# Reordering of the pair pipeline's slot table (projection, output-bias, feature turn and expert steps), with the bias add moved to follow a later expert

A Trainium2 kernel in raw Bass, reviewed for correctness before it was run.

## The reference

~~~python
import numpy as np
import jax
import jax.numpy as jnp
def _softmax(x, axis=-1):
    return jax.nn.softmax(x, axis=axis)
def _gelu(x):
    return jax.nn.gelu(x, approximate=True)
def _silu(x):
    return jax.nn.silu(x)
def _sigmoid(x):
    return jax.nn.sigmoid(x)
def _layernorm(x, axis=-1, eps=1e-05):
    m = jnp.mean(x, axis=axis, keepdims=True)
    v = jnp.var(x, axis=axis, keepdims=True)
    return (x - m) / jnp.sqrt(v + eps)
def _scatter_add(tgt, idx, src, axis=0):
    return tgt.at[idx].add(src)
def _segment_sum(src, seg, n):
    return jax.ops.segment_sum(src, seg, n)
kernel_name = 'mk_gps_d1_gnn_r8_4f7cbd'
def setup_inputs(seed: int=0):
    np.random.seed(seed)
    _w = jnp.asarray
    def _rec_inputs():
        import jax
        import jax.numpy as jnp
        _gk = jax.random.key(seed)
        x = -8.776e-05 + 1 * jax.random.normal(jax.random.fold_in(_gk, 1), (6250, 256), jnp.float32)
        src = jax.random.randint(jax.random.fold_in(_gk, 2), (100000,), 0, 6250, jnp.int32)
        dst = jax.random.randint(jax.random.fold_in(_gk, 3), (100000,), 0, 6250, jnp.int32)
        _o = jnp.argsort(dst, stable=True)
        src = src[_o]
        dst = dst[_o]
        edge_type_16 = jax.random.randint(jax.random.fold_in(_gk, 12), (100000,), 0, 16, jnp.int32)
        edge_weight1 = jax.random.uniform(jax.random.fold_in(_gk, 13), (100000, 1), jnp.float32, 0.0, 0.999998)
        return (x, src, dst, edge_type_16, edge_weight1)
    x, src, dst, edge_type_16, edge_weight1 = _rec_inputs()
    def _L0_gnn_setup():
        import jax, jax.numpy as jnp
        import numpy as np
        N_NODES = 2500
        N_EDGES = 40000
        NUM_RELS = 16
        IN_FEAT = 256
        OUT_FEAT = 256
        key = jax.random.key(seed)
        k_h, k_w, k_n, k_s, k_d, k_r = jax.random.split(key, 6)
        h = jax.random.normal(k_h, (N_NODES, IN_FEAT), dtype=jnp.float32)
        weight = jax.random.normal(k_w, (NUM_RELS, IN_FEAT, OUT_FEAT), dtype=jnp.float32)
        norm = jax.random.uniform(k_n, (N_EDGES, 1), dtype=jnp.float32)
        src = jax.random.randint(k_s, (N_EDGES,), 0, N_NODES, dtype=jnp.int32)
        dst = jax.random.randint(k_d, (N_EDGES,), 0, N_NODES, dtype=jnp.int32)
        rel_type = jax.random.randint(k_r, (N_EDGES,), 0, NUM_RELS, dtype=jnp.int32)
        return {'h': h, 'weight': weight, 'norm': norm, 'src': src, 'dst': dst, 'rel_type': rel_type}
    _L0_gnn_all = _L0_gnn_setup()
    _L0_gnn_in = {k: v for k, v in _L0_gnn_all.items() if k in ('weight',)}
    del _L0_gnn_all
    def _L0_mix_setup():
        import jax, jax.numpy as jnp
        import numpy as np
        B, N, C, H = (8, 2048, 256, 8)
        D = C // H
        GH = C // 4
        key = jax.random.key(seed)
        ks = jax.random.split(key, 6)
        s = 0.02
        return {'x': jax.random.normal(ks[0], (B, N, C), dtype=jnp.float32), 'Wqkv': jax.random.normal(ks[1], (C, 3 * C), dtype=jnp.float32) * s, 'Wproj': jax.random.normal(ks[2], (C, C), dtype=jnp.float32) * s, 'bproj': jnp.zeros((C,), dtype=jnp.float32), 'ln_g': jnp.ones((C,), dtype=jnp.float32), 'ln_b': jnp.zeros((C,), dtype=jnp.float32), 'Wg1': jax.random.normal(ks[3], (C, GH), dtype=jnp.float32) * s, 'bg1': jnp.zeros((GH,), dtype=jnp.float32), 'Wg2': jax.random.normal(ks[4], (GH, C), dtype=jnp.float32) * s, 'bg2': jnp.zeros((C,), dtype=jnp.float32)}
    _L0_mix_all = _L0_mix_setup()
    _L0_mix_in = {k: v for k, v in _L0_mix_all.items() if k in ('Wqkv', 'Wproj', 'bproj', 'ln_g', 'ln_b', 'Wg1', 'bg1', 'Wg2', 'bg2')}
    del _L0_mix_all
    def _L0_ffn_setup():
        import jax, jax.numpy as jnp
        import numpy as np
        NUM_EXPERTS = 8
        TOP_K = 2
        B, S, D = (8, 1024, 256)
        def _moe(tokens, router_w, w1, b1, w2, b2):
            N = tokens.shape[0]
            E = router_w.shape[0]
            logits = tokens.astype(jnp.float32) @ router_w.astype(jnp.float32).T
            probs = jax.nn.softmax(logits, axis=-1)
            rw, re = jax.lax.top_k(probs, TOP_K)
            if TOP_K > 1:
                rw = rw / jnp.maximum(rw.sum(-1, keepdims=True), 1e-12)
            rw = rw.astype(tokens.dtype)
            combine = jnp.zeros((N, E), tokens.dtype).at[jnp.arange(N)[:, None], re].set(rw)
            out = tokens
            for e in range(E):
                h = jax.nn.gelu(tokens @ w1[e] + b1[e], approximate=False)
                y = h @ w2[e] + b2[e]
                out = out + combine[:, e:e + 1] * y
            return out
        key = jax.random.key(seed)
        ks = jax.random.split(key, 4)
        scale = 1.0 / np.sqrt(D).astype(np.float32)
        return {'input_embeddings': jax.random.normal(ks[0], (B, S, D), jnp.float32), 'router_w': jax.random.normal(ks[1], (NUM_EXPERTS, D), jnp.float32) * scale, 'w1': jax.random.normal(ks[2], (NUM_EXPERTS, D, D), jnp.float32) * scale, 'b1': jnp.zeros((NUM_EXPERTS, D), jnp.float32), 'w2': jax.random.normal(ks[3], (NUM_EXPERTS, D, D), jnp.float32) * scale, 'b2': jnp.zeros((NUM_EXPERTS, D), jnp.float32)}
    _L0_ffn_all = _L0_ffn_setup()
    _L0_ffn_in = {k: v for k, v in _L0_ffn_all.items() if k in ('router_w', 'w1', 'b1', 'w2', 'b2')}
    del _L0_ffn_all
    return {'x': x, 'src': src, 'dst': dst, 'edge_type_16': edge_type_16, 'edge_weight1': edge_weight1, 'L0_gnn_weight': _L0_gnn_in['weight'], 'L0_mix_Wqkv': _L0_mix_in['Wqkv'], 'L0_mix_Wproj': _L0_mix_in['Wproj'], 'L0_mix_bproj': _L0_mix_in['bproj'], 'L0_mix_ln_g': _L0_mix_in['ln_g'], 'L0_mix_ln_b': _L0_mix_in['ln_b'], 'L0_mix_Wg1': _L0_mix_in['Wg1'], 'L0_mix_bg1': _L0_mix_in['bg1'], 'L0_mix_Wg2': _L0_mix_in['Wg2'], 'L0_mix_bg2': _L0_mix_in['bg2'], 'L0_ffn_router_w': _L0_ffn_in['router_w'], 'L0_ffn_w1': _L0_ffn_in['w1'], 'L0_ffn_b1': _L0_ffn_in['b1'], 'L0_ffn_w2': _L0_ffn_in['w2'], 'L0_ffn_b2': _L0_ffn_in['b2']}
def reference(x, src, dst, edge_type_16, edge_weight1, L0_gnn_weight, L0_mix_Wqkv, L0_mix_Wproj, L0_mix_bproj, L0_mix_ln_g, L0_mix_ln_b, L0_mix_Wg1, L0_mix_bg1, L0_mix_Wg2, L0_mix_bg2, L0_ffn_router_w, L0_ffn_w1, L0_ffn_b1, L0_ffn_w2, L0_ffn_b2):
    import jax
    import jax.numpy as jnp
    def _L0_gnn_ref(h, weight, norm, src, dst, rel_type):
        import jax, jax.numpy as jnp
        import numpy as np
        N_NODES = 2500
        N_EDGES = 40000
        NUM_RELS = 16
        IN_FEAT = 256
        OUT_FEAT = 256
        transformed = jnp.einsum('ni,rio->rno', h, weight)
        msg = transformed[rel_type, src] * norm
        out = jax.ops.segment_sum(msg, dst, num_segments=h.shape[0])
        return out
    def _L0_mix_ref(x, Wqkv, Wproj, bproj, ln_g, ln_b, Wg1, bg1, Wg2, bg2):
        import jax, jax.numpy as jnp
        import numpy as np
        B, N, C, H = (8, 2048, 256, 8)
        D = C // H
        GH = C // 4
        b, n, c = x.shape
        h, d = (H, D)
        qkv = (x @ Wqkv).reshape(b, n, 3, h, d)
        q, k, v = (qkv[:, :, 0], qkv[:, :, 1], qkv[:, :, 2])
        k = jax.nn.softmax(k, axis=1)
        context = jnp.einsum('bnhd,bnhv->bhdv', k, v)
        out = jnp.einsum('bnhd,bhdv->bnhv', q, context).reshape(b, n, c)
        mu = jnp.mean(x, axis=-1, keepdims=True)
        var = jnp.var(x, axis=-1, keepdims=True)
        xn = (x - mu) * jax.lax.rsqrt(var + 1e-05) * ln_g + ln_b
        hgate = jax.nn.gelu(xn @ Wg1 + bg1, approximate=False)
        gate = jax.nn.sigmoid(hgate @ Wg2 + bg2)
        return out * gate @ Wproj + bproj
    def _L0_ffn_ref(input_embeddings, router_w, w1, b1, w2, b2):
        import jax, jax.numpy as jnp
        import numpy as np
        NUM_EXPERTS = 8
        TOP_K = 2
        B, S, D = (8, 1024, 256)
        def _moe(tokens, router_w, w1, b1, w2, b2):
            N = tokens.shape[0]
            E = router_w.shape[0]
            logits = tokens.astype(jnp.float32) @ router_w.astype(jnp.float32).T
            probs = jax.nn.softmax(logits, axis=-1)
            rw, re = jax.lax.top_k(probs, TOP_K)
            if TOP_K > 1:
                rw = rw / jnp.maximum(rw.sum(-1, keepdims=True), 1e-12)
            rw = rw.astype(tokens.dtype)
            combine = jnp.zeros((N, E), tokens.dtype).at[jnp.arange(N)[:, None], re].set(rw)
            out = tokens
            for e in range(E):
                h = jax.nn.gelu(tokens @ w1[e] + b1[e], approximate=False)
                y = h @ w2[e] + b2[e]
                out = out + combine[:, e:e + 1] * y
            return out
        b, s, d = input_embeddings.shape
        tokens = input_embeddings.reshape(b * s, d)
        return _moe(tokens, router_w, w1, b1, w2, b2).reshape(b, s, d)
    xn = _layernorm(x, axis=-1)
    x = x + _L0_gnn_ref(xn, L0_gnn_weight, edge_weight1, src, dst, edge_type_16) + _L0_mix_ref(xn[None], L0_mix_Wqkv, L0_mix_Wproj, L0_mix_bproj, L0_mix_ln_g, L0_mix_ln_b, L0_mix_Wg1, L0_mix_bg1, L0_mix_Wg2, L0_mix_bg2)[0]
    x = x + _L0_ffn_ref(_layernorm(x, axis=-1)[None], L0_ffn_router_w, L0_ffn_w1, L0_ffn_b1, L0_ffn_w2, L0_ffn_b2)[0]
    return x
_drawn_inputs = setup_inputs
def setup_inputs(seed=0):
    import zlib
    import numpy as np
    out = dict(_drawn_inputs(seed))
    spreads = {'L0_mix_bproj': (0.0, 0.8),
     'L0_mix_ln_g': (1.0, 0.6),
     'L0_mix_ln_b': (0.0, 0.8),
     'L0_mix_bg1': (0.0, 0.8),
     'L0_mix_bg2': (0.0, 0.8),
     'L0_ffn_b1': (0.0, 0.8),
     'L0_ffn_b2': (0.0, 2.0)}
    factors = {'L0_mix_Wqkv': 8.0,
     'L0_mix_Wproj': 8.0,
     'L0_mix_Wg1': 8.0,
     'L0_mix_Wg2': 8.0,
     'L0_ffn_router_w': 4.879,
     'L0_ffn_w1': 4.852,
     'L0_ffn_w2': 4.367}
    for name, (base, spread) in spreads.items():
        noise = np.random.default_rng([zlib.crc32(name.encode()), seed]).standard_normal(out[name].shape)
        drawn = base * np.exp(spread * noise) if base else spread * noise
        out[name] = jnp.asarray(drawn.astype(out[name].dtype))
    for name, factor in factors.items():
        out[name] = (out[name] * factor).astype(out[name].dtype)
    return out
~~~

## The kernel before

This version passed the check below.

Parts that the change does not touch are left out, as marked.

~~~python
from contextlib import ExitStack
import concourse.bass as bass
from concourse import mybir
ALU = mybir.AluOpType
ACT = mybir.ActivationFunctionType
AX = mybir.AxisListType
F32 = mybir.dt.float32
F32R = mybir.dt.float32r
I32 = mybir.dt.int32
U32 = mybir.dt.uint32
P = 128
EPS = 1e-5
HI, LO = 0, 1
PASSES = ((HI, HI), (LO, HI), (HI, LO))
class Tally:
    def __init__(self, sem):
        self.sem, self.n = sem, 0
    def inc(self, instruction):
        instruction.then_inc(self.sem, 1)
        self.n = self.n + 1
    def link(self, eng, instruction):
        self.inc(instruction)
        eng.wait_ge(self.sem, self.n)
def gps_layer(nc, x, src, dst, rel, norm, Wr, Wqkv, Wproj, bproj, ln_g, ln_b, Wg1, bg1, Wg2, bg2,
              router_w, w1, b1, w2, b2, out):
    N, C = x.shape
    E = src.shape[0]
    R = Wr.shape[0]
    X = router_w.shape[0]
    G = Wg1.shape[1]
    NT = -(-N // P)
    TAIL = N - (NT - 1) * P
    NP = NT // 2
    CC = C // P
    HEAD = C // 8
    NB = P // HEAD
    EPT = 16
    SUP = 4
    ROOTS_SLOT = 7
    CUT = 3
    WIN = P
    STEP = 64
    SHIFT = 4
    TAIL_GROUPS = EPT // SUP + 1
    ER = 99
    EB = 8
    ET = ER * EB
    PAD_DST = -100000
    VW = P + 1
    KVW = C + CC * VW
    WC = 4
    AHEAD = 2 * X
    BEGUN = 1
    FAR = 1 << 19
    SLOTS = 7
    RING = 16
    assert N * EPT == E and NT == 2 * NP + 1 and NT % SLOTS == 0 and CC == 2
    assert -(-E // P) + SHIFT <= (8 * NP + TAIL_GROUPS) * SUP <= ET and 4 * EB * P == RING * C
    table = nc.dram_tensor("table", [NT * P * R, C], F32).ap()
    kv_d = nc.dram_tensor("kv_d", [NT, P, KVW], F32).ap()
    xt_d = nc.dram_tensor("xt_d", [NT, P, 2 * C], F32).ap()
    hg_d = nc.dram_tensor("hg_d", [NT, G, P], F32).ap()
    dsl_d = nc.dram_tensor("dsl_d", [P, ET], F32).ap()
    gnn_d = nc.dram_tensor("gnn_d", [NT * P, C], F32).ap()
    ctx = ExitStack()
    with ctx:
        def sb(name, shape, dt, where=ctx):
            return where.enter_context(nc.sbuf_tensor(name, shape, dt))
        def sem(name):
            return ctx.enter_context(nc.semaphore(name))
# ... lines 71 to 124 left out
        bank = [ctx.enter_context(nc.psum_tensor(f"bank{b}", [P, 512], F32)) for b in range(8)]
# ... lines 126 to 233 left out
        y_mm = sem("y_mm")
        y_add = sem("y_add")
        out_st = sem("out_st")
        dsl_st = sem("dsl_st")
# ... lines 238 to 264 left out
        ALL_ADDS = 3 * NT
# ... lines 266 to 268 left out
        def _(sp):
            sp.wait_ge(cleared, 1)
            for a, v in ((src_r, src), (rel_r, rel), (dst_r, dst), (norm_r, norm.rearrange("e a -> (e a)"))):
                a3 = a.rearrange("p (b e) -> p b e", b=EB)
                first = (ER - SHIFT) * P
                sp.dma_start(a3[SHIFT:ER, 0, :], v[0:first].rearrange("(p e) -> p e", e=P)).then_inc(edges_in, 16)
                mid = first + (EB - 2) * ER * P
                sp.dma_start(a3[:, 1:EB - 1, :], v[first:mid].rearrange("(b p e) -> p b e", p=ER, e=P)).then_inc(edges_in, 16)
# ... lines 277 to 330 left out
            def store_pair(p, nt):
                sp.wait_ge(y_add, 2 * X * p + X * nt + AHEAD)
                if nt == 2:
                    sp.dma_start(out[0:NP * 2 * P].rearrange("(a p) c -> p a c", p=P)[:, bass.ds(2 * p, 2), :],
# ... lines 335 to 489 left out
        def _(act):
# ... lines 491 to 575 left out
            def MSGS(i, s, groups):
                if s >= groups:
                    return
                S = 8 * i + s
# ... lines 580 to 592 left out
            def GATE_HI(p, nt):
                act.wait_ge(og_dve, p + 1)
                act.copy(og[:, HI, :, 0:nt * P], cols2(ogf, nt * P)).then_inc(og_hi, 1)
            def NORM(p, nt):
                act.wait_ge(shift_dve, 2 * p + 2)
                for a in range(nt):
# ... lines 599 to 601 left out
                for a in range(nt):
                    xk = xres[:, bass.ds(2 * p + a, 1), :].rearrange("p a c -> p (a c)")
                    act.activation(xk, xk, ACT.Identity, bias=nmr[:, a:a + 1],
                                   scale=rst1[:, a:a + 1]).then_inc(acc_act, 1)
            def TURN_HI(p, nt):
                act.wait_ge(tt_mm, p + 1)
                act.copy(tt[:, HI, :, 0:nt * P], cols2(bank[5][:], nt * P)).then_inc(tt_hi, 1)
            def WEIGHT(p, nt):
                act.wait_ge(gap_dve, p + 1)
                act.activation(th[:, 0:nt], dlt[:, 0:nt], ACT.Tanh, scale=0.5).then_inc(gap_act, 1)
            def COMBT_ACT(p, nt):
                act.wait_ge(ct_mm, p + 1)
                act.copy(ct[:, 0:nt * P], bank[5][0:X, 0:nt * P]).then_inc(ct_act, 1)
            def LAYER1(p, nt, e):
                T = X * p + e
# ... lines 617 to 626 left out
            def slot_of(i, s, groups, p1, n1, p2, n2):
                if s == 0 and not isinstance(i, int):
                    act.activation(small[0:1, 120:121], small[0:1, 121:122], ACT.Gelu).then_inc(table_kept, 1)
                in_slot(i, s, groups, p1, n1, p2, n2, MSGS=MSGS, GATE_ACT=GATE_ACT, GATE_HI=GATE_HI, NORM=NORM,
                        TURN_HI=TURN_HI, WEIGHT=WEIGHT, COMBT_ACT=COMBT_ACT, LAYER1=LAYER1)
            run(act, slot_of, NP, TAIL_GROUPS)
        @block.vector
        def _(dve):
            ch = Tally(dve_chain)
            dve.sem_inc(y_add, AHEAD)
            dve.sem_inc(h_lo, BEGUN)
            dve.sem_inc(h_act, 2 * BEGUN)
# ... lines 639 to 783 left out
            dve.wait_ge(setup_act, 8)
            dve.scalar_tensor_tensor(out=wqc[:, LO].rearrange("p c n -> p (c n)"), in0=bank[4][:], scalar=0.5,
                                     in1=halves(wqc[:, HI].rearrange("p c n -> p (c n)")), op0=ALU.mult,
                                     op1=ALU.subtract).then_inc(wqc_done, 1)
            dve.wait_ge(dve_chain, FLAG_READY)
            far = dve.value_load(flag[0:1, 0:1], min_val=0, max_val=NT * P * R)
            with dve.If(far > 0):
                dve.wait_ge(far_init, 3)
                dve.wait_ge(far_ld, 16 * (NT + 1))
                fch = Tally(dve_chain)
                with dve.Fori(0, ET) as t:
                    fch.n = ch.n + 3 * t
                    dcol = f_dsl[:, bass.ds(t, 1)]
                    dve.wait_ge(far_idx, t + 1)
                    dve.tensor_copy(f_i[:, 1:2], dcol).then_inc(far_dst, 1)
                    dve.tensor_scalar(f_turn, ones[:], dcol, None, ALU.mult).then_inc(far_turn, 1)
                    dve.wait_ge(far_row, t + 1)
                    fch.link(dve, dve.tensor_scalar(f_same, bank[6][:, 0:P], dcol, None, ALU.is_equal))
                    fch.link(dve, dve.tensor_tensor(f_turn, f_same, f_low, ALU.mult))
                    fch.link(dve, dve.tensor_reduce(f_dup, f_turn, AX.X, ALU.add))
                    dve.scalar_tensor_tensor(out=f_i[:, 2:3], in0=f_dup, scalar=float(FAR), in1=dcol,
                                             op0=ALU.mult, op1=ALU.add).then_inc(far_uniq, 1)
                    dve.wait_ge(far_in, 32 * t + 32)
                    dve.tensor_scalar(stg[:, 3, :], stg[:, 0, :], nrm[:, bass.ds(t, 1)], None,
                                      ALU.mult).then_inc(far_msg, 1)
                    dve.wait_ge(far_mm, t + 1)
                    dve.wait_ge(far_uniq, t + 1)
                    dve.tensor_tensor(stg[:, 2, :], bank[7][:, 0:C], stg[:, 1, :], ALU.add).then_inc(far_sum, 1)
                with dve.Fori(0, NT) as k:
                    dve.wait_ge(far_ld, 16 * k + 16 * (NT + 2))
                    xk = xres[:, bass.ds(k, 1), :]
                    dve.tensor_tensor(xk, xk, stg[:, 3:4, :], ALU.add).then_inc(far_x, 1)
            with dve.Else():
                dve.sem_inc(dve_chain, 3 * ET)
            ch.n = ch.n + 3 * ET
            def SELECT(i, s, groups):
                if s >= groups:
                    return
                S = 8 * i + s
                if s >= 2 or not isinstance(i, int) or i > 0:
                    dve.wait_ge(edge_mm, S - 1)
                dve.tensor_tensor(sel[:, (s % 2) * CUT:(s % 2 + 1) * CUT, :],
                                  edge_window(s // 2 % 2).unsqueeze(1).to_broadcast([P, CUT, P]),
                                  dpr[:, bass.ds(SUP * S, CUT)].unsqueeze(2).to_broadcast([P, CUT, P]),
                                  ALU.is_equal).then_inc(sel_done, 1)
                for j in range(CUT, SUP):
                    dve.tensor_scalar(sel_norm[:, (s % 2) * (SUP - CUT) + j - CUT, :], edge_window(s // 2 % 2),
                                      dpr[:, bass.ds(SUP * S + j, 1)], nrm[:, bass.ds(SUP * S + j, 1)],
                                      ALU.is_equal, ALU.mult).then_inc(sel_done, 1)
            def MSGS(i, s, groups):
                if s >= groups:
                    return
                S = 8 * i + s
                for j in range(CUT):
                    m = (s % 2) * CUT + j
                    dve.wait_ge(msg_hi, CUT * S + j + 1)
                    dve.scalar_tensor_tensor(out=ml[:, m, :], in0=stg[:, (s % 4) * SUP + j, :],
                                             scalar=nrm[:, bass.ds(SUP * S + j, 1)], in1=halves(mh[:, m, :]),
                                             op0=ALU.mult, op1=ALU.subtract).then_inc(msg_lo, 1)
            def adds(i, u):
                dve.wait_ge(edge_mm, 8 * i + min(2 * u + 2, TAIL_GROUPS if isinstance(i, int) and i == NP else 8))
                if not (isinstance(i, int) and i == 0 and u == 0):
                    dve.wait_ge(edge_add, adds_before(i, u))
                for a, b, t in window_parts(u % 2):
                    if isinstance(i, int) and not 0 <= 2 * i + u // 2 + t < NT:
                        continue
                    xk = xres[a:b, bass.ds(2 * i + u // 2 + t, 1), :].rearrange("p a c -> p (a c)")
                    dve.tensor_tensor(xk, bank[u % 2][a:b, 0:C], xk, ALU.add).then_inc(edge_add, 1)
            def WINDOW(i, s, groups):
                if s == 0 and not (isinstance(i, int) and i == 0):
                    adds(i - 1, 3)
                elif 0 < s <= groups:
                    adds(i, (s - 1) // 2)
            def LAST_WINDOW(i, s, groups):
                if groups == s:
                    WINDOW(i, s, groups)
            def cols2(t, n):
                return t.rearrange("p (c n) -> p c n", c=CC)[:, :, 0:n]
            def GATE(p, nt):
                n = nt * P
                dve.wait_ge(gate_act, 2 * p + 2)
                dve.wait_ge(out_mm, p + 1)
                dve.scalar_tensor_tensor(out=cols2(ogf, n), in0=cols2(gate, n), scalar=1.0,
                                         in1=cols2(bank[4][:], n), op0=ALU.add, op1=ALU.mult).then_inc(og_dve, 1)
            def GATE_LOW(p, nt):
                dve.wait_ge(og_hi, p + 1)
                dve.tensor_tensor(og[:, LO, :, 0:nt * P], cols2(ogf, nt * P),
                                  halves(og[:, HI, :, 0:nt * P]), ALU.subtract).then_inc(og_lo, 1)
            def STATS(p, nt):
                xp = xres[:, bass.ds(2 * p, nt), :]
                dve.wait_ge(proj_mm, p + 1)
                dve.wait_ge(edge_add, ALL_ADDS if isinstance(p, int) and p == NP else adds_before(p + 1, 1))
                ch.link(dve, dve.tensor_tensor(xp, bank[4][:].rearrange("p (a c) -> p a c", a=2)[:, 0:nt], xp, ALU.add))
                apart(dve)
                for a in range(nt):
                    ch.inc(dve.bn_stats(stats[:, a, :], xres[:, bass.ds(2 * p + a, 1), :].rearrange("p a c -> p (a c)")))
                dve.wait_ge(dve_chain, ch.n)
                apart(dve)
                for a in range(nt):
                    dve.bn_aggr(mv[:, a, :], stats[:, a, :]).then_inc(var2_ready, 1)
            def SHIFT(p, nt):
                dve.wait_ge(rstd2_ready, p + 1)
                dve.scalar_tensor_tensor(out=nmr[:, 0:nt], in0=mv[:, 0:nt, 0], scalar=-1.0, in1=rstd[:, 0:nt],
                                         op0=ALU.mult, op1=ALU.mult).then_inc(shift_dve, 1)
                dve.tensor_scalar(rst1[:, 0:nt], rstd[:, 0:nt], 1.0, None, ALU.add).then_inc(shift_dve, 1)
            def TURN_LOW(p, nt):
                dve.wait_ge(tt_hi, p + 1)
                dve.tensor_tensor(tt[:, LO, :, 0:nt * P], cols2(bank[5][:], nt * P),
                                  halves(tt[:, HI, :, 0:nt * P]), ALU.subtract).then_inc(tt_lo, 1)
            def TOP(p, nt):
                dve.wait_ge(logit_mm, p + 1)
                ch.link(dve, dve.tensor_copy(lg[:, 0:nt], bank[5][:, 0:nt * X].rearrange("p (a e) -> p a e", a=nt)))
                apart(dve)
                for a in range(nt):
                    ch.inc(dve.max(top[:, a, :], lg[:, a, :]))
                dve.wait_ge(dve_chain, ch.n)
                apart(dve)
                dve.tensor_tensor(dlt[:, 0:nt], top[:, 0:nt, 0], top[:, 0:nt, 1], ALU.subtract).then_inc(gap_dve, 1)
                for a in range(nt):
                    ch.inc(dve.max_index(smallu[:, a, :], top[:, a, :], lg[:, a, :]))
            def COMB(p, nt):
                dve.wait_ge(dve_chain, ch.n)
                ch.inc(dve.tensor_copy(idf[:, 0:nt], smallu[:, 0:nt]))
                dve.wait_ge(gap_act, p + 1)
                ch.inc(dve.tensor_scalar(wa[:, 0:nt], th[:, 0:nt], 0.5, 0.5, ALU.mult, ALU.add))
                ch.inc(dve.tensor_scalar(wb[:, 0:nt], th[:, 0:nt], -0.5, 0.5, ALU.mult, ALU.add))
                dve.wait_ge(dve_chain, ch.n)
                for a in range(nt):
                    ch.inc(dve.tensor_scalar(cb2[:, a, :], iota8[:], idf[:, a, 0:1], wa[:, a:a + 1], ALU.is_equal, ALU.mult))
                    ch.inc(dve.tensor_scalar(lg[:, a, :], iota8[:], idf[:, a, 1:2], wb[:, a:a + 1], ALU.is_equal, ALU.mult))
                dve.wait_ge(dve_chain, ch.n)
                dve.wait_ge(y_add, 2 * X * p + AHEAD)
                dve.tensor_tensor(comb[:, 0:nt], cb2[:, 0:nt], lg[:, 0:nt], ALU.add).then_inc(comb_dve, 1)
            def BIAS2_ADD(p, nt):
                dve.wait_ge(b2_mm, p + 1)
                dve.wait_ge(y_add, 2 * X * p + nt * 5 + AHEAD)
                xp = xres[:, bass.ds(2 * p, nt), :]
                dve.tensor_tensor(xp, bank[4][:].rearrange("p (a c) -> p a c", a=2)[:, 0:nt], xp,
                                  ALU.add).then_inc(b2_add, 1)
            def LOW(p, nt, e):
                n = nt * P
                dve.wait_ge(h_hi, X * p + e + 1)
                dve.tensor_tensor(ht[e % 2][:, LO, :, 0:n], cols2(hf[e % 2], n),
                                  halves(ht[e % 2][:, HI, :, 0:n]), ALU.subtract).then_inc(h_lo, 1)
            def ADD(p, nt, e):
                dve.wait_ge(y_mm, X * p + e + 1 + BEGUN)
                if e == 0:
                    dve.wait_ge(acc_act, 2 * p + nt)
                    dve.wait_ge(comb_dve, p + 1)
                elif e == 5:
                    dve.wait_ge(b2_add, p + 1)
                else:
                    dve.wait_ge(y_add, 2 * X * p + nt * e + AHEAD)
                for a in range(nt):
                    xk = xres[:, bass.ds(2 * p + a, 1), :].rearrange("p a c -> p (a c)")
                    dve.scalar_tensor_tensor(out=xk, in0=bank[6 + e % 2][:, a * C:(a + 1) * C],
                                             scalar=comb[:, a, e:e + 1], in1=xk, op0=ALU.mult,
                                             op1=ALU.add).then_inc(y_add, 1)
            def slot_of(i, s, groups, p1, n1, p2, n2):
                if not isinstance(i, int) and s == 0:
                    ch.n = ch.base + CHAIN2 * (i - 2)
                in_slot(i, s, groups, p1, n1, p2, n2, SELECT=SELECT, MSGS=MSGS, WINDOW=WINDOW, LAST_WINDOW=LAST_WINDOW, GATE=GATE,
                        GATE_LOW=GATE_LOW, STATS=STATS, SHIFT=SHIFT, TURN_LOW=TURN_LOW, TOP=TOP, COMB=COMB,
                        BIAS2_ADD=BIAS2_ADD, LOW=LOW, ADD=ADD)
            def before_loop():
                ch.base = ch.n
            def after_loop():
                ch.n = ch.base + CHAIN2 * (NP - 2)
            run(dve, slot_of, NP, TAIL_GROUPS, before_loop, after_loop)
        @block.tensor
        def _(pe):
            pe.wait_ge(consts, 8)
            for a, (rows, at, need) in enumerate(((erow[:, 0, :], 0, 1), (erow[:, 1, :], 2, 2), (norm_r, 4, 2))):
                pe.wait_ge(dve_chain, need)
                for j in range(EB):
                    mm = pe.transpose(bank[at + j // 4][:, (j % 4) * ER:(j % 4 + 1) * ER],
                                      rows[:, j * P:(j + 1) * P], ident[0:ER, 0:ER])
                mm.then_inc(setup_pe, 1)
            pe.wait_ge(mixw_in, 64)
            for c in range(CC):
                for d in range(CC):
                    mm = pe.transpose(bank[6][:, c * C + d * P:c * C + (d + 1) * P],
                                      wq_raw[:, d, c * P:(c + 1) * P], ident[:])
            mm.then_inc(setup_pe, 1)
            pe.wait_ge(vec_in, 8 * 16)
            pe.transpose(bank[7][:, 0:22], vrow[0:22, :], ident[0:22, 0:22])
            for c in range(CC):
                mm = pe.transpose(bank[7][:, 32 + c * X:32 + (c + 1) * X], rwr[:, c * P:(c + 1) * P], ident[0:X, 0:X])
            mm.then_inc(setup_pe, 1)
            pe.wait_ge(dve_chain, WG1_READY)
            pe.wait_ge(setup_act, 2)
            for c in range(CC):
                pe.matmul(bank[5][:, 0:G], lnbb[:, c, :], wg1_raw[:, c, :], start=(c == 0), stop=False)
            pe.matmul(bank[5][:, 0:G], ones[0:1, :], bg1r, start=False, stop=True)
            pe.matmul(bank[5][0:1, G:G + 1], cnt, ones[:, 0:1], start=True, stop=True).then_inc(setup_pe, 1)
            def three(dst, stat, mov, k0=0, chunks=CC):
                n = 0
                for c in range(chunks):
                    for a, b in PASSES:
                        mm = pe.matmul(dst, stat(a, c), mov(b, c), start=(n == 0), stop=(n == 3 * chunks - 1))
                        n += 1
                return mm
            def turn(k, b):
                pe.wait_ge(xn_ready, k + 1)
                if not isinstance(k, int) or k > 0:
                    pe.wait_ge(xt_lo, k)
                for c in range(CC):
                    mm = pe.transpose(bank[0][:, c * P:(c + 1) * P], xn[b][:, c * P:(c + 1) * P], ident[:])
                mm.then_inc(xt_psum, 1)
            def relations(k, b, j):
                if j % 2 == 0:
                    if j >= 4 or not isinstance(k, int) or k > 0:
                        pe.wait_ge(tbl_act, 4 * k + j // 2 - 1)
                else:
                    if j >= 4 or not isinstance(k, int) or k > 0:
                        pe.wait_ge(tbl_dve, 4 * k + (j - 3) // 2)
                w = 2 * (j % 2)
                three(bank[3 + j % 4][:], lambda a, c: xt[b][:, a, c, :],
                      lambda h, c: wreg[:, h, j // 2, c, w:w + 2, :].rearrange("p r o -> p (r o)")).then_inc(gnn_mm, 1)
            def tile_pe(k, i, b, nxt):
                pe.wait_ge(xt_lo, k + 1)
                if not isinstance(k, int) or k > 0:
                    pe.wait_ge(kv_cp, 2 * k)
                three(bank[1][:], lambda a, c: xt[b][:, a, c, :], lambda h, c: wkvg[:, h, c, 0:2 * C]).then_inc(kv_mm, 1)
                if not isinstance(k, int) or k > 0:
                    pe.wait_ge(hg_pre, k)
                three(bank[2][:, 0:G], lambda a, c: xt[b][:, a, c, :],
                      lambda h, c: wkvg[:, h, c, 2 * C:2 * C + G]).then_inc(hg_mm, 1)
                for j in range(4):
                    relations(k, b, j)
                if nxt:
                    turn(*nxt)
                pe.wait_ge(hg_act, k + 1)
                if not isinstance(k, int) or k > 0:
                    pe.wait_ge(hgt_cp, k)
                apart(pe)
                pe.transpose(bank[7][0:G, 0:P], hgn[:, 1, :], ident[:]).then_inc(hgt_psum, 1)
                for j in range(4, 8):
                    relations(k, b, j)
            pe.wait_ge(w_lo, 4)
            pe.wait_ge(dve_chain, MIXW_READY)
            turn(0, 0)
            tile_pe(0, 0, 0, (1, 1))
            tile_pe(1, 0, 1, (2, 0))
            with pe.Fori(1, NP) as i:
                tile_pe(2 * i, i, 0, (2 * i + 1, 1))
                tile_pe(2 * i + 1, i, 1, (2 * i + 2, 0))
            tile_pe(NT - 1, NP, 0, None)
            pe.wait_ge(kmax_up, NT)
            for c in range(CC):
                mm = pe.transpose(bank[0][:, c * P:(c + 1) * P], kmax[:, c * P:(c + 1) * P], ident[:])
            mm.then_inc(setup_pe, 1)
            pe.wait_ge(k_shift_diag, 2)
            pe.matmul(bank[1][:, 0:C], ones[:], dg[:], start=True, stop=True).then_inc(kmb_mm, 1)
            def contexts(i, first, last):
                for s in range(SLOTS):
                    pe.wait_ge(k_exp, SLOTS * i + s + 1)
                    rows = TAIL if last and s == SLOTS - 1 else P
                    for c in range(CC):
                        mm = pe.matmul(bank[2 + c][:, 0:VW], slot[0:rows, s, c * P:(c + 1) * P],
                                       slot[0:rows, s, C + c * VW:C + (c + 1) * VW],
                                       start=(first and s == 0), stop=(last and s == SLOTS - 1))
                    mm.then_inc(ctx_mm, 1)
            contexts(0, True, False)
            with pe.Fori(1, NT // SLOTS - 1) as i:
                contexts(i, False, False)
            contexts(NT // SLOTS - 1, False, True)
            pe.wait_ge(ctx_done, CC * NB)
            for d in range(CC):
                for c in range(CC):
                    mm = pe.matmul(bank[4][:, d * C + c * P:d * C + (c + 1) * P], wqt[:, c, d * P:(d + 1) * P],
                                   ctxbd[:, c, :], start=True, stop=True)
            mm.then_inc(setup_pe, 1)
            def SUMS(i, s, groups):
                if s >= groups:
                    return
                S = 8 * i + s
                u = s // 2
                if s % 2 == 0 and (u >= 2 or not isinstance(i, int) or i > 0):
                    pe.wait_ge(edge_add, adds_before(i, u - 1) if u else adds_before(i - 1, 3))
                pe.wait_ge(sel_done, (SUP - CUT + 1) * (S + 1))
                pe.wait_ge(gath[s % 4], 64 * (2 * i + s // 4 + 1))
                for j in range(CUT, SUP):
                    pe.matmul(bank[u % 2][:, 0:C], sel_norm[:, (s % 2) * (SUP - CUT) + j - CUT, :],
                              stg[:, (s % 4) * SUP + j, :], start=(s % 2 == 0 and j == CUT), stop=False)
                for j in range(CUT):
                    m = (s % 2) * CUT + j
                    pe.wait_ge(msg_lo, CUT * S + j + 1)
                    pe.matmul(bank[u % 2][:, 0:C], sel[:, m, :], mh[:, m, :], start=False, stop=False)
                    mm = pe.matmul(bank[u % 2][:, 0:C], sel[:, m, :], ml[:, m, :], start=False,
                                   stop=(j == CUT - 1 and (s % 2 == 1 or s == groups - 1)))
                mm.then_inc(edge_mm, 1)
            def OUT(p, nt):
                n = nt * P
                pe.wait_ge(xtp_in, 32 * p + 32)
                for v in range(CC):
                    mm = three(bank[4][:, v * 256:v * 256 + n], lambda a, c: wqc[:, a, c, v * P:(v + 1) * P],
                               lambda h, c: xtp[:, 0:nt, h * C + c * P:h * C + (c + 1) * P])
                mm.then_inc(out_mm, 1)
            def GATES(p, nt):
                n = nt * P
                if not isinstance(p, int) or p > 0:
                    pe.wait_ge(gap_dve, p)
                for v in range(CC):
                    mm = pe.matmul(bank[5][:, v * 256:v * 256 + n], wg2[:, v * P:(v + 1) * P],
                                   hgp[:, 0:nt, :].rearrange("p a n -> p (a n)"), start=True, stop=True)
                mm.then_inc(gate_mm, 1)
            def PROJ(p, nt):
                pe.wait_ge(og_lo, p + 1)
                for a in range(nt):
                    mm = three(bank[4][:, a * C:(a + 1) * C], lambda h, c: og[:, h, c, a * P:(a + 1) * P],
                               lambda h, c: wproj[:, h, c, :])
                mm.then_inc(proj_mm, 1)
            def TURN(p, nt):
                pe.wait_ge(tn_act, 2 * p + nt)
                for a in range(nt):
                    for c in range(CC):
                        mm = pe.transpose(bank[5][:, c * 256 + a * P:c * 256 + (a + 1) * P],
                                          tn[:, a, c * P:(c + 1) * P], ident[:])
                mm.then_inc(tt_mm, 1)
            def LOGIT(p, nt):
                pe.wait_ge(tt_lo, p + 1)
                for a in range(nt):
                    mm = three(bank[5][:, a * X:(a + 1) * X], lambda h, c: tt[:, h, c, a * P:(a + 1) * P],
                               lambda h, c: rwh[:, h, c, :])
                mm.then_inc(logit_mm, 1)
            def COMBT(p, nt):
                pe.wait_ge(comb_dve, p + 1)
                for a in range(nt):
                    mm = pe.transpose(bank[5][0:X, a * P:(a + 1) * P], comb[:, a, :], ident[:])
                mm.then_inc(ct_mm, 1)
            def BIAS2(p, nt):
                pe.wait_ge(ct_act, p + 1)
                if not isinstance(p, int) or p < NP:
                    pe.wait_ge(var2_ready, 2 * (p + 1) + (1 if isinstance(p, int) and p == NP - 1 else 2))
                for a in range(nt):
                    mm = pe.matmul(bank[4][:, a * C:(a + 1) * C], ct[:, a * P:(a + 1) * P], b2s[:],
                                   start=True, stop=True)
                mm.then_inc(b2_mm, 1)
            def LAYER1(p, nt, e):
                n = nt * P
                if e == 0:
                    pe.wait_ge(tt_lo, p + 1)
                if e >= 2 or not isinstance(p, int) or p > 0:
                    pe.wait_ge(h_act, 2 * (X * p + e) - 2 + 2 * BEGUN)
                for v in range(CC):
                    mm = three(bank[2 + e % 2][:, v * 256:v * 256 + n],
                               lambda a, c: wreg[:, a, e // WC, c, e % WC, v * P:(v + 1) * P],
                               lambda h, c: tt[:, h, c, 0:n])
                mm.then_inc(h_mm, 1)
            def LAYER2(p, nt, e):
                pe.wait_ge(h_lo, X * p + e + 1 + BEGUN)
                pe.wait_ge(y_add, 2 * X * p + (nt * (e - 1) if e else -2) + AHEAD)
                for a in range(nt):
                    mm = three(bank[6 + e % 2][:, a * C:(a + 1) * C], lambda h, c: ht[e % 2][:, h, c, a * P:(a + 1) * P],
                               lambda h, c: wreg[:, h, 2 + e // WC, c, e % WC, :])
                mm.then_inc(y_mm, 1)
            def slot_of(i, s, groups, p1, n1, p2, n2):
                in_slot(i, s, groups, p1, n1, p2, n2, SUMS=SUMS, OUT=OUT, GATES=GATES, PROJ=PROJ, TURN=TURN,
                        LOGIT=LOGIT, COMBT=COMBT, BIAS2=BIAS2, LAYER1=LAYER1, LAYER2=LAYER2)
            pe.wait_ge(dve_chain, FLAG_READY)
            far = pe.value_load(flag[0:1, 0:1], min_val=0, max_val=NT * P * R)
            with pe.If(far > 0):
                with pe.Fori(0, ET) as t:
                    pe.wait_ge(far_turn, t + 1)
                    pe.transpose(bank[6][:, 0:P], f_turn, ident[:]).then_inc(far_row, 1)
                    pe.wait_ge(far_msg, t + 1)
                    pe.matmul(bank[7][:, 0:C], f_same, stg[:, 3, :], start=True, stop=True).then_inc(far_mm, 1)
            pe.wait_ge(wqc_done, 1)
            run(pe, slot_of, NP, TAIL_GROUPS)
EDGE_PREP = 13
WG1_READY = EDGE_PREP + 7
FLAG_READY = WG1_READY + 3
MIXW_READY = FLAG_READY + 3
CHAIN2 = 15
SLOTS_OF_PAIR = (
    ("-WEIGHT", "*SELECT", "-LOW 1", "*MSGS", "*WINDOW", "-COMB", "-LAYER1 2", "-LAYER2 0", "+OUT", "+GATES",
     "*SUMS"),
    ("*SELECT", "-ADD 0", "-LOW 2", "+GATE_ACT", "*MSGS", "+GATE", "-LAYER1 3", "-LAYER2 1", "+GATE_HI", "*SUMS"),
    ("-ADD 1", "*SELECT", "-LOW 3", "*MSGS", "+GATE_LOW", "*WINDOW", "-LAYER1 4", "-LAYER2 2", "+PROJ", "-COMBT",
     "*SUMS"),
    ("-ADD 2", "*SELECT", "-LOW 4", "-COMBT_ACT", "*MSGS", "+STATS", "-LAYER1 5", "-LAYER2 3", "*SUMS"),
    ("-ADD 3", "*SELECT", "-LOW 5", "*MSGS", "+SHIFT", "*WINDOW", "-LAYER1 6", "+NORM", "-LAYER2 4", "-BIAS2",
     "*SUMS"),
    ("-ADD 4", "*SELECT", "-LOW 6", "*MSGS", "*LAST_WINDOW", "-BIAS2_ADD", "-LAYER1 7", "-LAYER2 5", "+TURN",
     "+TURN_HI", "*SUMS"),
    ("-ADD 5", "*SELECT", "+TURN_LOW", "-LOW 7", "*MSGS", "*WINDOW", "+LAYER1 0", "+LOGIT", "-LAYER2 6", "*SUMS"),
    ("-ADD 6", "*SELECT", "+LOW 0", "*MSGS", "+TOP", "+LAYER1 1", "-LAYER2 7", "-ADD 7", "*SUMS"),
)
def in_slot(i, s, groups, p1, n1, p2, n2, **steps):
    for entry in SLOTS_OF_PAIR[s]:
        name, *expert = entry[1:].split()
        if name not in steps:
            continue
        if entry[0] == "*":
            if groups:
                steps[name](i, s, groups)
        else:
            p, nt = (p1, n1) if entry[0] == "+" else (p2, n2)
            if nt:
                steps[name](p, nt, *map(int, expert))
def run(eng, slot_of, pairs, tail_groups, before_loop=None, after_loop=None):
    for s in range(8):
        slot_of(0, s, 8, None, 0, None, 0)
    for s in range(8):
        slot_of(1, s, 8, 0, 2, None, 0)
    if before_loop:
        before_loop()
    with eng.Fori(2, pairs) as i:
        for s in range(8):
            slot_of(i, s, 8, i - 1, 2, i - 2, 2)
    if after_loop:
        after_loop()
    for s in range(8):
        slot_of(pairs, s, tail_groups, pairs - 1, 2, pairs - 2, 2)
    for s in range(8):
        slot_of(pairs + 1, s, 0, pairs, 1, pairs - 1, 2)
    for s in range(8):
        slot_of(pairs + 2, s, 0, None, 0, pairs, 1)
_INS = ['x', 'src', 'dst', 'edge_type_16', 'edge_weight1', 'L0_gnn_weight', 'L0_mix_Wqkv', 'L0_mix_Wproj',
        'L0_mix_bproj', 'L0_mix_ln_g', 'L0_mix_ln_b', 'L0_mix_Wg1', 'L0_mix_bg1', 'L0_mix_Wg2', 'L0_mix_bg2',
        'L0_ffn_router_w', 'L0_ffn_w1', 'L0_ffn_b1', 'L0_ffn_w2', 'L0_ffn_b2']
def kernel(**inputs):
    import numpy as _np
    import concourse.bacc as _bacc
    from concourse import mybir as _mybir
    from concourse.bass_utils import run_bass_kernel_spmd as _run
    nc = _bacc.Bacc("TRN2", target_bir_lowering=False, num_devices=1, dynamic_dma_scratch_size=8192)
    arrays, args = {}, []
    for name in _INS:
        a = _np.ascontiguousarray(inputs[name])
        arrays[f"in_{name}"] = a
        args.append(nc.dram_tensor(f"in_{name}", a.shape, _mybir.dt.from_np(a.dtype), kind="ExternalInput").ap())
    args.append(nc.dram_tensor("out_x", inputs["x"].shape, _mybir.dt.float32, kind="ExternalOutput").ap())
    gps_layer(nc, *args)
    r = _run(nc, [arrays], core_ids=[0])
    return r.results[0]["out_x"]
~~~

## The change

The change rebalances the eight-slot software pipeline that interleaves edge sums, gating, routing and expert layers across the PE, ACT and DVE streams. The output projection moves to the start of slot 3, directly before `STATS`. The second-layer bias matmul moves to slot 5 and its add to slot 6, so the bias now joins the accumulator between experts 5 and 6. The feature transpose and `TURN_LOW` are issued earlier, so the next pair's first expert layer is ready sooner.

~~~diff
--- before.py
+++ after.py
@@ -915,9 +915,9 @@
                 dve.wait_ge(y_add, 2 * X * p + AHEAD)
                 dve.tensor_tensor(comb[:, 0:nt], cb2[:, 0:nt], lg[:, 0:nt], ALU.add).then_inc(comb_dve, 1)
             def BIAS2_ADD(p, nt):
                 dve.wait_ge(b2_mm, p + 1)
-                dve.wait_ge(y_add, 2 * X * p + nt * 5 + AHEAD)
+                dve.wait_ge(y_add, 2 * X * p + nt * 6 + AHEAD)
                 xp = xres[:, bass.ds(2 * p, nt), :]
                 dve.tensor_tensor(xp, bank[4][:].rearrange("p (a c) -> p a c", a=2)[:, 0:nt], xp,
                                   ALU.add).then_inc(b2_add, 1)
             def LOW(p, nt, e):
@@ -929,9 +929,9 @@
                 dve.wait_ge(y_mm, X * p + e + 1 + BEGUN)
                 if e == 0:
                     dve.wait_ge(acc_act, 2 * p + nt)
                     dve.wait_ge(comb_dve, p + 1)
-                elif e == 5:
+                elif e == 6:
                     dve.wait_ge(b2_add, p + 1)
                 else:
                     dve.wait_ge(y_add, 2 * X * p + nt * e + AHEAD)
                 for a in range(nt):
@@ -1159,17 +1159,17 @@
 SLOTS_OF_PAIR = (
     ("-WEIGHT", "*SELECT", "-LOW 1", "*MSGS", "*WINDOW", "-COMB", "-LAYER1 2", "-LAYER2 0", "+OUT", "+GATES",
      "*SUMS"),
     ("*SELECT", "-ADD 0", "-LOW 2", "+GATE_ACT", "*MSGS", "+GATE", "-LAYER1 3", "-LAYER2 1", "+GATE_HI", "*SUMS"),
-    ("-ADD 1", "*SELECT", "-LOW 3", "*MSGS", "+GATE_LOW", "*WINDOW", "-LAYER1 4", "-LAYER2 2", "+PROJ", "-COMBT",
+    ("-ADD 1", "*SELECT", "-LOW 3", "*MSGS", "+GATE_LOW", "*WINDOW", "-LAYER1 4", "-LAYER2 2", "-COMBT",
      "*SUMS"),
-    ("-ADD 2", "*SELECT", "-LOW 4", "-COMBT_ACT", "*MSGS", "+STATS", "-LAYER1 5", "-LAYER2 3", "*SUMS"),
-    ("-ADD 3", "*SELECT", "-LOW 5", "*MSGS", "+SHIFT", "*WINDOW", "-LAYER1 6", "+NORM", "-LAYER2 4", "-BIAS2",
+    ("-ADD 2", "*SELECT", "-LOW 4", "-COMBT_ACT", "*MSGS", "+PROJ", "+STATS", "-LAYER1 5", "-LAYER2 3", "*SUMS"),
+    ("-ADD 3", "*SELECT", "-LOW 5", "*MSGS", "+SHIFT", "*WINDOW", "-LAYER1 6", "+NORM", "-LAYER2 4",
      "*SUMS"),
-    ("-ADD 4", "*SELECT", "-LOW 6", "*MSGS", "*LAST_WINDOW", "-BIAS2_ADD", "-LAYER1 7", "-LAYER2 5", "+TURN",
-     "+TURN_HI", "*SUMS"),
-    ("-ADD 5", "*SELECT", "+TURN_LOW", "-LOW 7", "*MSGS", "*WINDOW", "+LAYER1 0", "+LOGIT", "-LAYER2 6", "*SUMS"),
-    ("-ADD 6", "*SELECT", "+LOW 0", "*MSGS", "+TOP", "+LAYER1 1", "-LAYER2 7", "-ADD 7", "*SUMS"),
+    ("-ADD 4", "*SELECT", "-LOW 6", "*MSGS", "*LAST_WINDOW", "-LAYER1 7", "+TURN",  "+TURN_HI", "-LAYER2 5", "-BIAS2",
+     "*SUMS"),
+    ("+TURN_LOW", "-ADD 5", "*SELECT", "-LOW 7", "*MSGS", "-BIAS2_ADD", "*WINDOW", "-LAYER2 6", "+LAYER1 0", "+LOGIT", "*SUMS"),
+    ("-ADD 6", "*SELECT", "+LOW 0", "*MSGS", "+TOP", "-LAYER2 7", "+LAYER1 1", "-ADD 7", "*SUMS"),
 )
 def in_slot(i, s, groups, p1, n1, p2, n2, **steps):
     for entry in SLOTS_OF_PAIR[s]:
         name, *expert = entry[1:].split()
~~~

## The check

The check is the build for the chip, then a run in the instruction-level simulator with its race detector on. The run must end, and the outputs must be finite and agree with the reference within bounds. The ways it can end:

A. it passes
B. a data race: two accesses to the same memory (SBUF, PSUM or DRAM) that nothing orders, a PSUM bank conflict among them
C. a semaphore race: a wait that different increments can meet, or an increment or clear that is not ordered with a wait and can change what the wait sees
D. deadlock or hang: instructions wait on each other for ever, whether the build finds the cycle, the simulator stops, or the run times out
E. NaN or inf turns up in an output or on the way
F. wrong values: finite, but they differ from the reference by more than the check allows
G. a read of memory that was never written or still holds another tile's data, or an access out of bounds
H. the build refuses the kernel: no space, an operand or instruction that the hardware rules do not allow, or a check of the builder such as low-precision accumulation
I. the chip stops the program with an error

## The review, before the run

Sizes: N = 6250 gives NT = 49, NP = 24, X = 8 and TAIL_GROUPS = 5. In trip i, "+" steps act on pair i-1 and "-" steps on pair i-2. Trips 25 and 26 run with `groups` = 0, so every "*" step is skipped there.

**Accumulator order (`y_add`, `b2_add`).** ADD 5 now takes the plain wait for nt*5. `BIAS2_ADD` follows it in slot 6 and waits for nt*6, which ADD 0 to ADD 5 supply. ADD 6 waits `b2_add`, and ADD 7 waits nt*7. LAYER2 6 and LAYER2 7 wait nt*5 and nt*6, supplied by ADD 4 and ADD 5. The counts are right, also for nt = 1.

**Bank 4.** The sequence is OUT, GATE, PROJ, STATS, BIAS2, BIAS2_ADD, then the next OUT.
- PROJ waits `og_lo`, which lies behind GATE's read.
- BIAS2 waits `var2_ready` of the next pair, behind the linked read in STATS.
- The next OUT follows LAYER2 0. That step waits for LOW 0 and for `y_add` through ADD 6, and ADD 6 waited `b2_add`. This holds in trips 25 and 26 as well. Safe.

**`tt`.** TURN still follows LAYER1 7 on PE, so `tt_mm` covers the last reads before `TURN_HI` and `TURN_LOW` overwrite. Safe.

**Deadlock.** `TURN_LOW` now blocks DVE ahead of ADD 5. It needs TURN_HI, then TURN, then NORM, then SHIFT, and SHIFT is in DVE slot 4. LAYER2 5 now follows TURN on PE and needs only LOW 5 and ADD 3. `BIAS2_ADD` needs BIAS2 from PE slot 5. STATS needs PROJ, which is first on PE in slot 3 and needs GATE_LOW from DVE slot 2. No cycle found.

**Bank 5 is the doubtful place.** GATES writes it in slot 0, and GATE_ACT on ACT evacuates it in slot 1. COMBT (PE, slot 2) then writes `bank[5][0:X, a * P:(a + 1) * P]`. COMBT's only wait is `pe.wait_ge(comb_dve, p + 1)`, which concerns COMB in DVE slot 0 and says nothing about GATE_ACT.

In the old table PROJ stood just before COMBT. Its `pe.wait_ge(og_lo, p + 1)` goes back through GATE_LOW, GATE_HI and GATE to `dve.wait_ge(gate_act, 2 * p + 2)`. That was the explicit edge, and moving PROJ to slot 3 puts it after COMBT.

In trips with edge work an indirect path remains. SUMS of slot 1 waits `msg_lo`, hence ACT's MSGS, which stands behind GATE_ACT in ACT's order.

In trip 25 MSGS and SUMS do not run. There p1 = 24 (nt = 1) and p2 = 23 (nt = 2). PE's waits after GATES(24) and up to COMBT(23) are:
- LAYER1 3 waits `h_act` for expert 1.
- LAYER2 1 waits LOW 1 and `y_add` with nt*0.
- LAYER1 4 waits `h_act` for expert 2, which ACT runs in slot 0, before GATE_ACT.
- LAYER2 2 waits LOW 2 and ADD 0. Both stand ahead of GATE in DVE slot 1.
- COMBT waits `comb_dve`.

None of these is reached through GATE_ACT(24). COMBT(23) writes partitions 0 to 7, columns 0 to 255 of bank 5. GATE_ACT(24) must read columns 0 to 127 of all partitions for v = 0. These are the same bytes on two engines with no ordering. PE will probably arrive well after ACT because four groups of 12 matmuls lie between, so the values may come out right. A detector that works from ordering still sees a write racing a read. The Trainium skill's PSUM page also requires engines to be kept apart by bank and quadrant.

**Second weakening on bank 5.** TURN now precedes BIAS2, whose `ct_act` wait used to order COMBT_ACT's read before TURN's write. What remains includes `tn_act` from NORM, behind COMBT_ACT only by ACT's program order. That probably suffices, but it is thinner.

**The rest.** `ct` and `comb` reuse is still covered by `ct_mm` and `y_add`. Shapes, dtypes, allocation and numerics are unchanged, apart from fp32 addition order. GATE_ACT's body is not shown, but `gate` has to be evacuated from bank 5, and GATE waits two `gate_act` increments per pair.

Least trust: COMBT against GATE_ACT on bank 5 in trip 25.

Chances: A 9%, B 84%, C 2%, D 2%, E 0.5%, F 1.5%, G 0.5%, H 0.3%, I 0.2%.

Forecast: B

## The result

The version failed with a data race.

~~~text
PsumBankConflict: PSUM bank conflict (core 0): PE WRITE(bank5) and the earlier Activation READ(bank5) both use PSUM bank 5, partitions 0-31, and nothing orders them: the earlier instruction is Activation instruction #1938 and engine PE is only synchronized with Activation instructions through #1936. Two engines may not access one 2048-byte PSUM bank within the same 32-partition quadrant at the same time, reads included and whether or not their bytes overlap (here partitions 0-127 on Activation and 0-7 on PE): the bank is one single-ported RAM per partition and the hardware does not arbitrate. On trn2 the NEFF runs to completion and NRT reports TRAINIUM_NC_ERROR_TYPE_PSUM_COLLISION (NRT_EXEC_COMPLETED_WITH_ERR, code 1004), a colliding read can return corrupted data and a colliding Activation or DVE write is mostly dropped; measured for every pairing of a PE write, an Activation read or write and a DVE read or write in one block, clean across quadrants and across banks. Order the two with a semaphore wait, or put them on different banks. (neuron-cc's scheduler fences such pairs, in a pass concourse does not run; Tile serializes the accesses to each PSUM bank.)
Prior Instruction I-2029 : ACT Activation out=[dt.float32@raw_set+256:[[4096, 128], [1, 128]]] in=[dt.float32@bank5_set+256:[[512, 128], [1, 128]], dt.float32@small_set+1:[[160, 128], [1, 1]], 0.5, 0] func=ActivationFunctionType.Tanh  update:S[gate_act]++1
Current Instruction I-5566 :  PE Matmult wait:S[comb_dve]>=24 out=[dt.float32@bank5_set:[[512, 8], [1, 128]]] in=[dt.float32@ident_set:[[128, 128], [1, 128]], dt.float32@raw_set+3072:[[4096, 128], [1, 8]]] start_tensor_calc=True stop_tensor_calc=True is_transpose=True tile_size=(128, 32) tile_position=(0, 0) 
~~~

## The repair

A later version passed the same check. Against the failing version:

~~~diff
--- before.py
+++ after.py
@@ -1103,18 +1103,20 @@
                 mm.then_inc(tt_mm, 1)
             def LOGIT(p, nt):
                 pe.wait_ge(tt_lo, p + 1)
                 for a in range(nt):
                     mm = three(bank[5][:, a * X:(a + 1) * X], lambda h, c: tt[:, h, c, a * P:(a + 1) * P],
                                lambda h, c: rwh[:, h, c, :])
                 mm.then_inc(logit_mm, 1)
             def COMBT(p, nt):
                 pe.wait_ge(comb_dve, p + 1)
+                if not isinstance(p, int) or p < NP:
+                    pe.wait_ge(gate_act, 2 * p + 4)
                 for a in range(nt):
                     mm = pe.transpose(bank[5][0:X, a * P:(a + 1) * P], comb[:, a, :], ident[:])
                 mm.then_inc(ct_mm, 1)
             def BIAS2(p, nt):
                 pe.wait_ge(ct_act, p + 1)
                 if not isinstance(p, int) or p < NP:
                     pe.wait_ge(var2_ready, 2 * (p + 1) + (1 if isinstance(p, int) and p == NP - 1 else 2))
                 for a in range(nt):
                     mm = pe.matmul(bank[4][:, a * C:(a + 1) * C], ct[:, a * P:(a + 1) * P], b2s[:],
~~~

## Why

The fault comes from moving "+PROJ" out of slot 2 of `SLOTS_OF_PAIR`. In the old table "+PROJ" stood directly before "-COMBT" in slot 2; in the new one it is gone from slot 2 and is PE's first step in slot 3.

The tool's instruction can be placed by counting. The PE transpose waits `S[comb_dve]>=24`. `COMBT` waits `comb_dve` for `p + 1`, so p = 23. NP is 24, so pair 23 is a "-" pair in `slot_of(pairs + 1, s, 0, pairs, 1, pairs - 1, 2)`, which is trip 25. Its "+" pair is 24 with one row tile. The write covers 8 partitions and columns 0 to 127, the a = 0 transpose.

The earlier instruction is a Tanh activation that reads 128 columns of bank 5 from column 256 and increments `gate_act`. That is the second chunk of the gate evacuation for the one-tile pair 24, `GATE_ACT` in slot 1 of the same trip.

Before the change, PE passed PROJ(24) before COMBT(23). `pe.wait_ge(og_lo, p + 1)` needs GATE_LOW. GATE_LOW needs GATE_HI, and GATE_HI needs GATE. GATE waits `dve.wait_ge(gate_act, 2 * p + 2)`. So PE knew that both gate reads were done, although COMBT never asked.

After the change the waits left on PE between GATES(24) and COMBT(23) reach no further than ACT's expert 2 step in slot 0. LAYER1 4 waits `h_act` for experts up to 2. LAYER2 2 waits LOW 2 and ADD 0, both ahead of GATE on DVE. `comb_dve` comes from COMB in DVE slot 0. This agrees with the message: PE is synchronized with ACT only through #1936, and the read is #1938.

In trips 2 to 24 another path still orders the pair. SUMS of slot 1 waits `msg_lo`, DVE's MSGS waits `msg_hi`, and ACT's MSGS, which appears to raise it in lines left out, stands behind GATE_ACT in slot 1. In trip 25 `groups` is 0 and `in_slot` skips every "*" step, so the path is gone. The run reached this trip before it reported anything.

The repair adds to COMBT:

`if not isinstance(p, int) or p < NP:`
`pe.wait_ge(gate_act, 2 * p + 4)`

GATE counts two `gate_act` increments per pair, so pair p + 1 is complete at 2(p + 2) = 2p + 4. For p = 23 that is 50, the total over 25 pairs. The guard leaves out p = 24, where no next gate exists and a wait for 52 could never be met. The increment sits on the reading activation itself, so the wait means the read has completed. This is a real cure. It also makes the edge explicit in the loop trips, where it had depended on the edge steps.

The repair is these two lines only. The moved BIAS2, BIAS2_ADD, TURN and TURN_LOW steps, the nt * 6 wait and the `e == 6` branch are unchanged in the version that passed, and they all stand in slots 5 to 7, so they take no wait from PE between GATES and COMBT. Moving "+PROJ" back ahead of "-COMBT" should also restore the order, not run.

The first-chunk read, which would overlap the write in bytes, was unordered too. The #1936 bound agrees with it, but the tool names only the second chunk. The body of `GATE_ACT` is left out; its reads are known here from the message and from GATE's wait.

## On a chip

It could do harm: the Trainium skill's PSUM page measures that a TensorE write meeting a ScalarE read in one bank and quadrant raises `PSUM_COLLISION`, ends with status 1004 and mostly gives the reader wrong data. Whether the two would meet in time is not shown; in the code two expert steps of 12 matmuls each stand on PE between LAYER1 4's wait on ACT's expert 2 and COMBT, so the read may usually be over, but nothing guarantees it.

## The review in hindsight

The review named the cause, the bank and the trip, and forecast B. The deciding step was to ask what COMBT's only wait, `comb_dve`, says about GATE_ACT, and then to see that the removed neighbour PROJ had carried the edge through `og_lo`. It next looked for a substitute path, found SUMS, `msg_lo` and MSGS, and checked it in trip 25, where `groups` is 0.

One detail differs from the run. The review rested on the first-chunk read and called the two accesses "the same bytes". The tool reported the second-chunk read, columns 256 to 383, against a write of columns 0 to 127: the two share the bank and partitions 0 to 7 but no column. The review did cite the bank and quadrant rule, so the forecast did not depend on the bytes.

Its second doubt, TURN before BIAS2 against COMBT_ACT's read, is answered by the order of the steps: COMBT_ACT stands before NORM in ACT's order and TURN waits `tn_act`, which NORM appears to raise in lines left out. The repaired version passed with that order unchanged.

## What to carry to other kernels

When a step is moved in a software pipeline, list every wait it contained and ask which later steps on that engine relied on it without waiting themselves. Repeat the question in the prologue and drain trips, where skipped steps can take the substitute path away. For PSUM, look for order per bank and 32-partition quadrant rather than per byte, and put the wait on the evacuating read in the step that writes the bank next.
